# A change to a kernel

A Trainium2 kernel in raw Bass. Each change is traced through the code before it is run; then its result is given, and at the end why.

## The kernel

This version passes the check below. Parts that the changes do not touch are left out, as marked.

~~~python
TW = 128
def build(nc, t):
    import concourse.bass as bass
    from concourse import mybir
    from concourse.alu_op_type import AluOpType as ALU
    from contextlib import ExitStack, contextmanager
    F32, U32, I32 = mybir.dt.float32, mybir.dt.uint32, mybir.dt.int32
    ACT = mybir.ActivationFunctionType
    AX = mybir.AxisListType.X
    ds = bass.ds
    P = 128
    B, L, D = t["x"].shape
    NT = B * L // P
    TG = 4
    NG = NT // TG
    GPB = NG // B
    GW = TG * P
    KB = D // P
    DI = t["out_proj"].shape[0]
    IB = DI // P
    NH = 8
    HD = DI // NH
    NS = 64
    TAPS = 4
    XB = IB + 2
    F = t["fc"].shape[1]
    FB = F // P
    AH, DK = 16, 16
    S2 = t["ctxT"].shape[2]
    KT = S2 // 2
    E, _, H = t["Wup"].shape
    HB = H // P
    NTOK = B * L
    SUB = TW // P
    ROWS = NTOK + TW
    MT = 80
    RW = D + 1 + E
    EPS = 1e-5
    NEG = -3.4028234663852886e38
    with ExitStack() as ctx:
        def sb(name, shape, dt=F32):
            return ctx.enter_context(nc.sbuf_tensor(name, shape, dt))
        def sem(name):
            return ctx.enter_context(nc.semaphore(name))
        ps = ctx.enter_context(nc.psum_tensor("ps", [P, 8, 512], F32))
        X = sb("X", [P, NT, D])
        HR = sb("HR", [P, NT, D])
        consts = sb("consts", [P, 4, P])
        ident, upto, after, ones = (consts[:, i, :] for i in range(4))
# ... lines 50 to 53 left out
        rowv = sb("rowv", [P, t["rows"].shape[0]])
        r1 = sb("r1", [P, 4096])
        r2 = sb("r2", [P, 4096])
        EP = t["in_proj"].shape[1]
# ... lines 58 to 64 left out
        wq, wk, wv, wo = (sb(n, [P, KB, D]) for n in ("wq", "wk", "wv", "wo"))
        ctxT = sb("ctxT", [P, KB, B * S2])
        kbd = sb("kbd", [P, KB, B, 8 * S2])
        vone = sb("vone", [P, 2, B, AH, DK + 1])
        qmask_i = sb("qmask_i", [P, L // P, S2], I32)
        qmask = qmask_i[:, :, :].bitcast(F32)
        kmask_i = sb("kmask_i", [P, B, S2], I32)
        kmask = kmask_i[:, :, :].bitcast(F32)
        wg = sb("wg", [P, KB, E])
        bdn = sb("bdn", [E, D])
        CO = {"ln1w": 0, "ln1b": 2, "ln2w": 4, "ln2b": 6, "fcb": 8, "bq": 16, "bk": 18, "normw": 20,
              "convw": 24, "convb": 24 + XB * TAPS}
        RO = {"dtb": 0, "alog": 8, "dpar": 16, "projb": 16 + DI, "bo": 16 + DI + D, "bv": 16 + DI + 2 * D, "tri": 16 + DI + 3 * D,
              "tstart": 16 + DI + 3 * D + E * E}
        slots = nc.dram_tensor("slots", [E * ROWS, RW], F32, kind="Internal").ap()
        def col(name, i):
            return colv[:, CO[name] + i:CO[name] + i + 1]
        st = sb("st", [P, NT, 6])
        mean = sb("mean", [P, NT])
        var = sb("var", [P, NT])
        std = sb("std", [P, NT])
        rstd = sb("rstd", [P, NT])
# ... lines 87 to 89 left out
        nrm = sb("nrm", [P, TG, D])
        nT = sb("nT", [P, KB, GW])
# ... lines 92 to 98 left out
        SCR = 11136
        scr = sb("scr", [P, SCR])
        at = [0]
        def cut(n):
            at[0] += n
            assert at[0] <= SCR, at
            return scr[:, at[0] - n:at[0]]
# ... lines 106 to 118 left out
        qT = cut(KB * GW).rearrange("p (k n) -> p k n", k=KB)
        sc = [cut(4 * S2).rearrange("p (h n) -> p h n", h=4) for _ in range(2)]
        pr = [cut(4 * S2).rearrange("p (h n) -> p h n", h=4) for _ in range(2)]
        pT = [cut(8 * P).rearrange("p (h n) -> p h n", h=8) for _ in range(2)]
        cx = cut(D)
        cxT = cut(KB * P).rearrange("p (k n) -> p k n", k=KB)
        yT = sb("yT", [P, IB, P])
        sq = sb("sq", [P, DI])
        mk = [sb(f"mk{i}", [P, S2]) for i in range(2)]
        kTs = sb("kTs", [P, B * S2])
        small = {n: sb("s_" + n, [P, TG, NH]) for n in
                 ("raw", "abs", "e", "w", "lw", "wm", "eq", "den", "q", "dt", "a")}
# ... lines 131 to 136 left out
        smx = [sb(f"smx{i}", [P, 4]) for i in range(2)]
        rsum = sb("rsum", [P, AH])
# ... lines 139 to 177 left out
        dve_pad, pool_pad, act_pad, pe_pad, sp_pad = (sem(n) for n in ("dve_pad", "pool_pad", "act_pad", "pe_pad", "sp_pad"))
        dve_names = ("ln_var n_ready nT_ready dt_abs dt_w a_ready conv_done xdt_ready gm_ready w_ready y1_ready "
                     "state_ready yg_ready rms_var h_done wout_ready "
                     "b_var b_n b_nT b_res "
                     "k_flat kv_ready c_var c_n c_q c_sc pT_hi cx_ready c_out c_max "
                     "d_var d_n d_nT d_lg d_shift sel_ready pos_ready cw_ready cwT_ready d_bias tab_ready xT_ready meta_ready y_ready aneg_in").split()
        pe_names = ("nT_ps dt_ps x_ps z_ps c_ps xT_ps bg_ps seg_ps off_ps st_ps y_ps yT_ps op_ps "
                    "b_nT_ps b_up_ps b_dn_ps k_ps v_ps c_nT_ps q_ps sc_ps pT_ps ctx_ps cxT_ps co_ps "
                    "d_nT_ps lg_ps pos_ps cwT_ps db_ps t_ps u_ps dn_ps").split()
        act_names = ("ln_std dt_e dt_lw x_ev x_act z_act c_exp xs_ready e_ready ss_ready rms_std yT_ready "
                     "b_std b_gel c_std p_ready pT_lo cxT_ready d_std d_exp d_gel aneg_exp").split()
        pool_names = "aU_ready xsD_ready xw_ready sdec_ready y1d_ready b_x c_sub rows_gone y_gone".split()
        S = {n: sem(n) for n in dve_names + pe_names + act_names + pool_names}
        def bank(i, n=512):
            return ps[:, i, 0:n]
        def heads(ap):
            return ap.rearrange("p (h n) -> p h n", h=NH)
        def over(ap, n):
            return ap.unsqueeze(2).to_broadcast([ap.shape[0], ap.shape[1], n])
        @contextmanager
        def batch_groups(eng):
            with eng.Fori(0, B) as b:
                with eng.Fori(0, GPB) as gi:
                    yield b, gi, eng.snap(b * GPB + gi)
        def load_expert(eng, e, s):
            for dst, src in ((wup[s], t["Wup"].rearrange("e (k p) f -> e p k f", p=P)),
                             (wdn[s], t["Wdown"].rearrange("e (k p) d -> e p k d", p=P)),
                             (bup[s][:, :], t["bup"])):
                eng.dma_start(dst, src[ds(e, 1)].squeeze(0)).then_inc(exp_in[s], 16)
        block = ctx.enter_context(nc.Block())
        @block.sync
        def _(sp):
# ... lines 210 to 229 left out
            assert len(att) == 9
            sp.wait_ge(S["h_done"], NT + 1)
            sp.wait_ge(S["b_dn_ps"], NT + 1)
            load_expert(sp, 0, 0)
            acc = t["out"].rearrange("(t p) d -> p t d", p=P)
# ... lines 235 to 245 left out
            def read_tile(k):
                at_row = sp.value_load(tiletab[0:1, ds(k, 1)], min_val=0, max_val=E * ROWS - TW)
                sp.wait_ge(S["t_ps"], k + 1)
                sp.wait_ge(S["meta_ready"], k + 1)
                sp.sem_inc(sp_pad, 1)
                sp.dma_start(xt, slots[ds(at_row, TW), :].rearrange("(r p) n -> p r n", p=P)).then_inc(xt_in, 16)
            def feed(e, s, another):
                first = sp.value_load(tab[0:1, ds(E + e, 1)], min_val=0, max_val=60)
                tiles = sp.value_load(tab[0:1, ds(e, 1)], min_val=1, max_val=NTOK // TW)
                read_tile(first + 1)
                if another:
                    sp.wait_ge(S["dn_ps"], first * SUB + 1)
                    sp.sem_inc(sp_pad, 1)
                    load_expert(sp, e + 1, 1 - s)
                with sp.Fori(1, tiles) as j:
                    read_tile(sp.snap(first + j) + 1)
# ... lines 262 to 268 left out
        def _(dve):
            n = [0]
            def c(ins):
                n[0] += 1
                ins.then_inc(dve_step, 1)
            def f():
                dve.wait_ge(dve_step, n[0])
            def restart():
                if n[0]:
                    f()
                dve.sem_clear(dve_step)
                n[0] = 0
            TT, TS, STT = dve.tensor_tensor, dve.tensor_scalar, dve.scalar_tensor_tensor
            def moments(a, m):
                s = slice(a, a + m)
                c(TT(la[:, s], st[:, s, 1], st[:, s, 4], ALU.add))
                c(TT(lb[:, s], st[:, s, 1], st[:, s, 4], ALU.subtract))
                c(TT(lc[:, s], st[:, s, 2], st[:, s, 5], ALU.add))
                f()
                c(TS(mean[:, s], la[:, s], 0.5, None, ALU.mult))
                c(STT(var[:, s], lb[:, s], 0.25, lb[:, s], ALU.mult, ALU.mult))
                c(TS(lc[:, s], lc[:, s], 1.0 / D, EPS, ALU.mult, ALU.add))
                f()
                return TT(var[:, s], lc[:, s], var[:, s], ALU.add)
# ... lines 293 to 385 left out
                    def before(j):
                        s = j % 2
                        i = TG * g + j
                        dve.wait_ge(S["xs_ready"], i + 1 + 1)
                        TT(heads(xdt[s]), heads(xs[s]), over(small["dt"][:, j, :], HD), ALU.mult).then_inc(S["xdt_ready"], 1)
                        dve.wait_ge(S["bg_ps"], i + 1 + 1)
                        c(dve.tensor_copy(bst[s], ps[:, 5, 0:NS]))
                        TT(gm[s], ps[:, 5, P:2 * P], upto, ALU.mult).then_inc(S["gm_ready"], 1)
# ... lines 394 to 429 left out
            with dve.Fori(0, NG) as g:
# ... lines 431 to 433 left out
                f()
                moments(0, TG).then_inc(S["b_var"], 1)
                dve.wait_ge(S["b_std"], g + 1 + 1)
                c(dve.reciprocal(rstd[:, 0:TG], std[:, 0:TG]))
                f()
                dve.wait_ge(S["b_nT_ps"], KB * g + 1)
                for j in range(TG):
                    i = TG * g + j
                    ins = TS(nrm[:, j, :], HR[:, ds(i, 1), :].squeeze(1), mean[:, j:j + 1], rstd[:, j:j + 1],
                             ALU.subtract, ALU.mult)
                    c(ins) if j < TG - 1 else ins.then_inc(S["b_n"], 1)
                for k in range(KB):
                    dve.wait_ge(S["b_nT_ps"], KB * g + k + 1 + 1)
                    TS(nT[:, k, :], bank(k), col("ln2w", k), col("ln2b", k), ALU.mult, ALU.add).then_inc(S["b_nT"], 1)
                for j in range(TG):
                    i = TG * g + j
                    hr = HR[:, ds(i, 1), :].squeeze(1)
                    dve.wait_ge(S["b_dn_ps"], i + 1 + 1)
                    c(TT(hr, hr, ps[:, 6 + j % 2, 0:D], ALU.add))
                    f()
                    TT(hr, hr, rowv[:, RO["projb"]:RO["projb"] + D], ALU.add).then_inc(S["b_res"], 1)
                restart()
            dve.wait_ge(att_in, 9 * 16)
            for k in range(KB):
                dve.wait_ge(S["k_ps"], k + 1 + 1)
                c(TS(kTs[:, :], ps[:, k, 0:B * S2], col("bk", k), None, ALU.add))
                f()
# ... lines 461 to 466 left out
            for kt in range(2):
                for b in range(B):
                    u = kt * B + b
                    dve.wait_ge(S["v_ps"], u + 1 + 1)
                    c(TT(vone[0:KT, kt, b, :, 0:DK], ps[0:KT, 2 + u, 0:D].rearrange("p (h n) -> p h n", h=AH),
                         rowv[0:KT, RO["bv"]:RO["bv"] + D].rearrange("p (h n) -> p h n", h=AH), ALU.add))
            c(TS(qmask, qmask_i[:, :, :], 1, NEG, ALU.is_equal, ALU.mult))
            TS(kmask, kmask_i[:, :, :], 1, NEG, ALU.is_equal, ALU.mult).then_inc(S["kv_ready"], 1)
            restart()
            dve.wait_ge(S["b_x"], NT + 1)
            with batch_groups(dve) as (b, gi, g):
                for j in range(TG):
                    i = TG * g + j
                    c(dve.bn_stats(st[:, j, :], X[:, ds(i, 1), :].squeeze(1)))
                f()
                moments(0, TG).then_inc(S["c_var"], 1)
                dve.wait_ge(S["c_std"], g + 1 + 1)
                c(dve.reciprocal(rstd[:, 0:TG], std[:, 0:TG]))
                f()
                dve.wait_ge(S["c_nT_ps"], KB * g + 1)
                for j in range(TG):
                    i = TG * g + j
                    ins = TS(nrm[:, j, :], X[:, ds(i, 1), :].squeeze(1), mean[:, j:j + 1], rstd[:, j:j + 1],
                             ALU.subtract, ALU.mult)
                    c(ins) if j < TG - 1 else ins.then_inc(S["c_n"], 1)
                for k in range(KB):
                    dve.wait_ge(S["c_nT_ps"], KB * g + k + 1 + 1)
                    ins = dve.tensor_copy(nT[:, k, :], bank(k))
                    ins.then_inc(S["c_q"], 1)
                for k in range(KB):
                    dve.wait_ge(S["q_ps"], KB * g + k + 1 + 1)
                    TS(qT[:, k, :], bank(2 + k), col("bq", k), 1.0 / DK ** 0.5, ALU.add, ALU.mult).then_inc(S["c_q"], 1)
                def scores(u):
                    s = u % 2
                    j = u // 4
                    i = TG * g + j
                    if u % 4 == 0:
                        c(TT(mk[j % 2][:, :], qmask[:, ds(gi * TG + j, 1), :].squeeze(1),
                             kmask[:, ds(b, 1), :].squeeze(1), ALU.min))
                        f()
                    dve.wait_ge(S["sc_ps"], 16 * g + u + 1 + 1)
                    TT(sc[s].rearrange("p (c h) n -> p c h n", c=2),
                       ps[:, 2 + 2 * s:4 + 2 * s, 0:2 * S2].rearrange("p c (h n) -> p c h n", h=2),
                       mk[j % 2][:, :].unsqueeze(1).unsqueeze(1).to_broadcast([P, 2, 2, S2]), ALU.add).then_inc(S["c_sc"], 1)
                    dve.wait_ge(S["c_sc"], 16 * g + u + 1 + 1)
                    dve.tensor_reduce(smx[s][:, :], sc[s], AX, ALU.max).then_inc(S["c_max"], 1)
                def turned(u):
                    s = u % 2
                    dve.wait_ge(S["pT_ps"], 16 * g + u + 1 + 1)
                    dve.tensor_copy(pT[s][0:KT, 4:8, :], ps[0:KT, 7, :].rearrange("p (h n) -> p h n", h=4)).then_inc(S["pT_hi"], 1)
                def normalise(j):
                    i = TG * g + j
                    dve.wait_ge(S["ctx_ps"], i + 1 + 1)
                    acc = ps[:, 1, 0:AH * (DK + 1)].rearrange("p (h n) -> p h n", h=AH)
                    c(dve.reciprocal(rsum[:, :], acc[:, :, DK]))
                    f()
                    TT(cx.rearrange("p (h n) -> p h n", h=AH), acc[:, :, 0:DK], over(rsum[:, :], DK), ALU.mult).then_inc(S["cx_ready"], 1)
                def output(j):
                    i = TG * g + j
                    xr = X[:, ds(i, 1), :].squeeze(1)
                    dve.wait_ge(S["co_ps"], i + 1 + 1)
                    c(TT(xr, xr, ps[:, 0, D:2 * D], ALU.add))
                    f()
                    TT(xr, xr, rowv[:, RO["bo"]:RO["bo"] + D], ALU.add).then_inc(S["c_out"], 1)
                scores(0)
                for u in range(16):
                    if u + 1 < 16:
                        scores(u + 1)
                    turned(u)
                    if u % 4 == 3:
                        normalise(u // 4)
                        output(u // 4)
                dve.wait_ge(S["c_out"], TG * g + TG + 1)
                dve.sem_inc(dve_pad, 1)
                restart()
            c(dve.memset(padrow, 0.0))
            f()
            c(dve.tensor_copy(padrow[:, D:D + 1], tokid[:, NT:NT + 1]))
            c(dve.tensor_copy(run, rowv[:, RO["tstart"]:RO["tstart"] + E]))
            restart()
            with dve.Fori(0, NG) as g:
# ... lines 548 to 550 left out
                f()
                moments(0, TG).then_inc(S["d_var"], 1)
                dve.wait_ge(S["d_std"], g + 1 + 1)
                c(dve.reciprocal(rstd[:, 0:TG], std[:, 0:TG]))
                f()
# ... lines 556 to 558 left out
                for j in range(TG):
                    i = TG * g + j
                    ins = TS(rowx[:, j, 0:D], X[:, ds(i, 1), :].squeeze(1), mean[:, j:j + 1], rstd[:, j:j + 1],
                             ALU.subtract, ALU.mult)
                    c(ins) if j < TG - 1 else ins.then_inc(S["d_n"], 1)
                for k in range(KB):
                    dve.wait_ge(S["d_nT_ps"], KB * g + k + 1 + 1)
                    dve.tensor_copy(nT[:, k, :], bank(k)).then_inc(S["d_nT"], 1)
                dve.wait_ge(S["lg_ps"], g + 1 + 1)
                dve.tensor_copy(lg, ps[:, 2, 0:TG * E].rearrange("p (j e) -> p j e", j=TG)).then_inc(S["d_lg"], 1)
# ... lines 569 to 573 left out
                for j in range(TG):
                    c(dve.max_index(tix[:, j, :], top[:, j, :], lg[:, j, :]))
                TT(tsh, top[:, :, 0:3], top[:, :, 0:1].to_broadcast([P, TG, 3]), ALU.subtract).then_inc(S["d_shift"], 1)
                f()
                c(dve.tensor_copy(tixf, tix))
# ... lines 579 to 584 left out
                TT(sel, sel, oh[:, :, 2, :], ALU.add).then_inc(S["sel_ready"], 1)
                dve.wait_ge(S["d_exp"], g + 1 + 1)
                c(dve.tensor_reduce(tsum, tex, AX, ALU.add))
                f()
# ... lines 589 to 619 left out
            NK = NTOK // TW
# ... lines 621 to 655 left out
            def take_rows(k):
                dve.wait_ge(S["t_ps"], k + 1 + 1)
                dve.tensor_copy(xT, ps[:, 0, 0:KB * TW].rearrange("p (k n) -> p k n", k=KB)).then_inc(S["xT_ready"], 1)
            def take_meta(k):
                dve.tensor_copy(meta, xt[:, :, D:RW]).then_inc(S["meta_ready"], 1)
# ... lines 661 to 680 left out
        def _(act):
            A = act.activation
# ... lines 683 to 690 left out
            with act.Fori(0, NG) as g:
# ... lines 692 to 696 left out
                for k in range(XB):
                    pp = P if k < IB else NS
                    act.wait_ge(S["x_ps"], XB * g + k + 1 + 1)
                    A(pre[0:pp, k, TAPS - 1:TAPS - 1 + GW], ps[0:pp, k % 2, :], ACT.Copy).then_inc(S["x_ev"], 1)
                for j in range(TG):
                    act.wait_ge(S["z_ps"], TG * g + j + 1 + 1)
                    A(zs[:, j, :], bank(j % 2), ACT.Silu).then_inc(S["z_act"], 1)
                for k in range(XB):
                    pp = P if k < IB else NS
# ... lines 706 to 708 left out
                act.wait_ge(S["c_ps"], g + 1 + 1)
                A(cexp[:, :, :, :].rearrange("p a j h -> p (a j h)"), bank(7, 3 * TG * NH), ACT.Exp).then_inc(S["c_exp"], 1)
                def before(j):
                    s = j % 2
                    i = TG * g + j
                    act.wait_ge(S["xT_ps"], i + 1 + 1)
                    A(xs[s], bank(4), ACT.Copy).then_inc(S["xs_ready"], 1)
                    act.wait_ge(S["seg_ps"], i + 1 + 1)
                    A(wgt[s].rearrange("p (c h) n -> p c (h n)", c=2), ps[:, 2:4, :], ACT.Exp).then_inc(S["e_ready"], 1)
                def after_(j):
                    i = TG * g + j
                    act.wait_ge(S["yg_ready"], i + 1 + 1)
                    act.wait_ge(S["ss_ready"], i + 1)
                    A(sq[:, :], ygat[:, j, :], ACT.Square, accum_out=ss[:, j:j + 1]).then_inc(S["ss_ready"], 1)
# ... lines 723 to 727 left out
                act.wait_ge(S["rms_var"], g + 1 + 1)
                A(sstd[:, :], sv[:, :], ACT.Sqrt).then_inc(S["rms_std"], 1)
                for j in range(TG):
                    i = TG * g + j
                    act.wait_ge(S["yT_ps"], i + 1 + 1)
                    A(yT[:, :, :].rearrange("p k n -> p (k n)"), bank(1 + 6 * (j % 2)), ACT.Copy).then_inc(S["yT_ready"], 1)
            with act.Fori(0, NG) as g:
                act.wait_ge(S["b_var"], g + 1 + 1)
                A(std[:, 0:TG], var[:, 0:TG], ACT.Sqrt).then_inc(S["b_std"], 1)
                act.wait_ge(S["b_dn_ps"], TG * g + 1)
                for m in range(FB):
                    act.wait_ge(S["b_up_ps"], FB * g + m + 1 + 1)
                    A(gT[:, m, :], bank(2 + m % 4), ACT.Gelu, bias=col("fcb", m)).then_inc(S["b_gel"], 1)
            with act.Fori(0, NG) as g:
                act.wait_ge(S["c_var"], g + 1 + 1)
                A(std[:, 0:TG], var[:, 0:TG], ACT.Sqrt).then_inc(S["c_std"], 1)
                for u in range(16):
                    s = u % 2
                    act.wait_ge(S["c_sub"], 16 * g + u + 1 + 1)
                    A(pr[s], sc[s], ACT.Exp).then_inc(S["p_ready"], 1)
                    act.wait_ge(S["pT_ps"], 16 * g + u + 1 + 1)
                    A(pT[s][0:KT, 0:4, :].rearrange("p h n -> p (h n)"), ps[0:KT, 6, :], ACT.Copy).then_inc(S["pT_lo"], 1)
                    if u % 4 == 3:
                        i = TG * g + u // 4
                        act.wait_ge(S["cxT_ps"], i + 1 + 1)
                        A(cxT.rearrange("p k n -> p (k n)"), ps[:, 0, 0:D], ACT.Copy).then_inc(S["cxT_ready"], 1)
            with act.Fori(0, NG) as g:
                act.wait_ge(S["d_var"], g + 1 + 1)
                A(std[:, 0:TG], var[:, 0:TG], ACT.Sqrt).then_inc(S["d_std"], 1)
                act.wait_ge(S["d_shift"], g + 1 + 1)
                A(tex[:, :, :], tsh[:, :, :], ACT.Exp).then_inc(S["d_exp"], 1)
            act.wait_ge(S["tab_ready"], 1 + 1)
            def hidden(e, s, ep):
                first = act.value_load(tab[0:1, ds(E + e, 1)], min_val=0, max_val=60)
                tiles = act.value_load(tab[0:1, ds(e, 1)], min_val=1, max_val=NTOK // TW)
                act.wait_ge(exp_in[s], 3 * 16 * ep + 3 * 16)
                act.sem_inc(act_pad, 1)
                with act.Fori(0, tiles) as j:
                    k = act.snap(first + j)
                    act.wait_ge(S["dn_ps"], SUB * k + 1)
                    for m in range(HB):
                        act.wait_ge(S["u_ps"], HB * k + m + 1 + 1)
                        A(eT[:, m, :], bank(2 + m % 4, TW), ACT.Gelu, bias=bup[s][:, m:m + 1]).then_inc(S["d_gel"], 1)
            with act.Fori(0, E // 2) as ep:
                for s in range(2):
                    hidden(act.snap(2 * ep + s), s, ep)
        @block.gpsimd
        def _(pool):
            TT = pool.tensor_tensor
            for name in pool_names:
                pool.sem_inc(S[name], 1)
            with batch_groups(pool) as (b, _, g):
                def before(j):
# ... lines 781 to 784 left out
                    pool.wait_ge(S["seg_ps"], i + 1)
                    TT(aU, upto.unsqueeze(1).to_broadcast([P, NH, P]), over(small["a"][:, j, :], P), ALU.mult).then_inc(S["aU_ready"], 1)
                    pool.wait_ge(S["xs_ready"], i + 1 + 1)
                    TT(xsD[s], xs[s], rowv[:, RO["dpar"]:RO["dpar"] + DI], ALU.mult).then_inc(S["xsD_ready"], 1)
                    if j == 0:
                        pool.wait_ge(S["c_exp"], g + 1 + 1)
                    pool.wait_ge(S["xdt_ready"], i + 1 + 1)
                    TT(heads(xw[s]), heads(xdt[s]), over(cexp[:, 1, j, :], HD), ALU.mult).then_inc(S["xw_ready"], 1)
                def main(j):
                    s = j % 2
                    i = TG * g + j
                    pool.wait_ge(S["state_ready"], i + b + 1 + 1)
                    pool.wait_ge(S["off_ps"], i + 1 + 1)
                    TT(heads(sdec[0:NS, :]), heads(state[0:NS, :]), over(cexp[0:NS, 2, j, :], HD), ALU.mult).then_inc(S["sdec_ready"], 1)
                    pool.wait_ge(S["y1_ready"], i + 1 + 1)
                    pool.wait_ge(S["xsD_ready"], i + 1 + 1)
                    TT(y1, y1, xsD[s], ALU.add).then_inc(S["y1d_ready"], 1)
# ... lines 802 to 842 left out
        def _(pe):
# ... lines 844 to 847 left out
            def turn_group(ready, done, g, src=nrm):
                pe.wait_ge(S[ready], g + 1 + 1)
                for k in range(KB):
                    for j in range(TG):
                        ins = pe.transpose(ps[:, k, j * P:(j + 1) * P], src[:, j, k * P:(k + 1) * P], ident)
                    ins.then_inc(S[done], 1)
# ... lines 854 to 937 left out
            pe.wait_ge(mlp_in, 2 * 16)
            pe.wait_ge(S["h_done"], NT + 1)
            with pe.Fori(0, NG) as g:
                turn_group("b_n", "b_nT_ps", g)
                pe.wait_ge(S["b_nT"], KB * g + KB + 1)
                for m in range(FB):
                    pe.wait_ge(S["b_gel"], FB * g + max(m - 3, 0) + 1)
                    for k in range(KB):
                        ins = mm(bank(2 + m % 4), wfc[:, k, m * P:(m + 1) * P], nT[:, k, :], start=(k == 0), stop=(k == KB - 1))
                    ins.then_inc(S["b_up_ps"], 1)
                pe.wait_ge(S["b_gel"], FB * g + FB + 1)
                for j in range(TG):
                    i = TG * g + j
                    pe.wait_ge(S["b_res"], TG * g + max(j - 1, 0) + 1)
                    for m in range(FB):
                        ins = mm(ps[:, 6 + j % 2, 0:D], gT[:, m, j * P:(j + 1) * P], wproj[:, m, :], start=(m == 0), stop=(m == FB - 1))
                    ins.then_inc(S["b_dn_ps"], 1)
            pe.wait_ge(att_in, 9 * 16)
            pe.wait_ge(S["b_nT"], KB * NG + 1)
            for m in range(KB):
                for k in range(KB):
                    ins = mm(ps[:, m, 0:B * S2], wk[:, k, m * P:(m + 1) * P], ctxT[:, k, :], start=(k == 0), stop=(k == KB - 1))
                ins.then_inc(S["k_ps"], 1)
            for kt in range(2):
                for b in range(B):
                    for k in range(KB):
                        c0 = b * S2 + kt * KT
                        ins = mm(ps[0:KT, 2 + kt * B + b, 0:D], ctxT[:, k, c0:c0 + KT], wv[:, k, :], start=(k == 0), stop=(k == KB - 1))
                    ins.then_inc(S["v_ps"], 1)
            pe.wait_ge(S["kv_ready"], 1 + 1)
            with pe.Fori(0, B) as b:
                with pe.Fori(0, GPB) as gi:
                    g = pe.snap(b * GPB + gi)
                    pe.wait_ge(S["c_out"], TG * g + 1)
                    turn_group("c_n", "c_nT_ps", g)
                    for m in range(KB):
                        pe.wait_ge(S["c_q"], 2 * KB * g + KB + 1)
                        for k in range(KB):
                            ins = mm(bank(2 + m), wq[:, k, m * P:(m + 1) * P], nT[:, k, :], start=(k == 0), stop=(k == KB - 1))
                        ins.then_inc(S["q_ps"], 1)
                    pe.wait_ge(S["c_q"], 2 * KB * g + 2 * KB + 1)
                    def scores(u):
                        s, j, k, q = u % 2, u // 4, u % 4 // 2, u % 2
                        pe.wait_ge(S["c_sc"], 16 * g + max(u - 1, 0) + 1)
                        for r in range(2):
                            c0 = (4 * q + 2 * r) * S2
                            ins = mm(ps[:, 2 + 2 * s + r, 0:2 * S2], qT[:, k, j * P:(j + 1) * P],
                                     kbd[:, k, ds(b, 1), c0:c0 + 2 * S2].squeeze(1), start=True, stop=True)
                        ins.then_inc(S["sc_ps"], 1)
                    def values(u):
                        s, j, q = u % 2, u // 4, u % 4
                        pe.wait_ge(S["p_ready"], 16 * g + u + 1 + 1)
                        pe.wait_ge(S["pT_lo"], 16 * g + u + 1)
                        pe.wait_ge(S["pT_hi"], 16 * g + u + 1)
                        for h in range(4):
                            for kt in range(2):
                                w = 2 * h + kt
                                ins = pe.transpose(ps[0:KT, 6 + w // 4, (w % 4) * P:(w % 4 + 1) * P],
                                                   pr[s][:, h, kt * KT:(kt + 1) * KT], ident)
                        ins.then_inc(S["pT_ps"], 1)
                        pe.wait_ge(S["pT_lo"], 16 * g + u + 1 + 1)
                        pe.wait_ge(S["pT_hi"], 16 * g + u + 1 + 1)
                        if q == 0:
                            pe.wait_ge(S["cx_ready"], TG * g + j + 1)
                        for h in range(4):
                            hh = 4 * q + h
                            for kt in range(2):
                                ins = mm(ps[:, 1, hh * (DK + 1):(hh + 1) * (DK + 1)], pT[s][0:KT, 2 * h + kt, :],
                                         vone[0:KT, kt, ds(b, 1), hh, :].squeeze(1), start=(kt == 0), stop=(kt == 1))
                        if q == 3:
                            ins.then_inc(S["ctx_ps"], 1)
                    def output(j):
                        i = TG * g + j
                        pe.wait_ge(S["cx_ready"], i + 1 + 1)
                        pe.wait_ge(S["c_out"], i + 1)
                        for k in range(KB):
                            ins = pe.transpose(ps[:, 0, k * P:(k + 1) * P], cx[:, k * P:(k + 1) * P], ident)
                        ins.then_inc(S["cxT_ps"], 1)
                        pe.wait_ge(S["cxT_ready"], i + 1 + 1)
                        for k in range(KB):
                            ins = mm(ps[:, 0, D:2 * D], cxT[:, k, :], wo[:, k, :], start=(k == 0), stop=(k == KB - 1))
                        ins.then_inc(S["co_ps"], 1)
                    scores(0)
                    for u in range(16):
                        if u + 1 < 16:
                            scores(u + 1)
                        values(u)
                        if u % 4 == 3:
                            output(u // 4)
            pe.wait_ge(S["c_out"], NT + 1)
            with pe.Fori(0, NG) as g:
                turn_group("d_n", "d_nT_ps", g, rowx)
# ... lines 1030 to 1045 left out
                for j in range(TG):
                    pe.wait_ge(S["d_bias"], TG * g + max(j - 1, 0) + 1)
                    mm(ps[:, 5 + j % 2, 0:D], cwT[:, j, :], bdn[:, :], start=True, stop=True).then_inc(S["db_ps"], 1)
            def turn_tile(k):
                pe.wait_ge(xt_in, 16 * (k + 1))
                pe.wait_ge(S["xT_ready"], k + 1)
                for m in range(KB):
                    for r in range(SUB):
                        ins = pe.transpose(ps[:, 0, m * TW + r * P:m * TW + (r + 1) * P], xt[:, r, m * P:(m + 1) * P], ident)
                ins.then_inc(S["t_ps"], 1)
            pe.wait_ge(S["d_bias"], NT + 1)
            pe.wait_ge(S["tab_ready"], 1 + 1)
            turn_tile(0)
# ... lines 1059 to 1082 left out
def kernel(**inputs):
# ... lines 1084 to 1091 left out
    P = 128
    idx = np.arange(P)
    def cols(v):
        return v.reshape(-1, P).T
    def halves(v):
        out = np.zeros((P, v.shape[1]), v.dtype)
        out[:v.shape[0]] = v
        return out
# ... lines 1100 to 1128 left out
    t = {k: nc.dram_tensor("in_" + k, v.shape, mybir.dt.from_np(v.dtype), kind="ExternalInput").ap()
         for k, v in arrays.items()}
    t["out"] = nc.dram_tensor("out_x", (2048 + P, 256), mybir.dt.float32, kind="ExternalOutput").ap()
# ... lines 1132 to 1135 left out
~~~

## The check

Each version is built for the chip and then run in the instruction-level simulator with its race detector on. The run must end, and the outputs must be finite and agree with the reference within bounds. A version can fail by a data race, a semaphore race, a deadlock, NaN or inf, wrong values, a read of memory that it has not written, or a refusal by the build. The simulator fills memory that was never written with NaN and refuses most reads of bytes that still belong to an earlier tile.

## Change 1, to the kernel above

~~~diff
--- before.py
+++ after.py
@@ -124,7 +124,7 @@
         cxT = cut(KB * P).rearrange("p (k n) -> p k n", k=KB)
         yT = sb("yT", [P, IB, P])
         sq = sb("sq", [P, DI])
-        mk = [sb(f"mk{i}", [P, S2]) for i in range(2)]
+        mk = sb("mk", [P, S2])
         kTs = sb("kTs", [P, B * S2])
         small = {n: sb("s_" + n, [P, TG, NH]) for n in
                  ("raw", "abs", "e", "w", "lw", "wm", "eq", "den", "q", "dt", "a")}
@@ -179,13 +179,13 @@
         dve_names = ("ln_var n_ready nT_ready dt_abs dt_w a_ready conv_done xdt_ready gm_ready w_ready y1_ready "
                      "state_ready yg_ready rms_var h_done wout_ready "
                      "b_var b_n b_nT b_res "
-                     "k_flat kv_ready c_var c_n c_q c_sc pT_hi cx_ready c_out c_max "
+                     "kv_ready c_var c_n c_nT c_q c_sc cx_ready c_out c_max "
                      "d_var d_n d_nT d_lg d_shift sel_ready pos_ready cw_ready cwT_ready d_bias tab_ready xT_ready meta_ready y_ready aneg_in").split()
         pe_names = ("nT_ps dt_ps x_ps z_ps c_ps xT_ps bg_ps seg_ps off_ps st_ps y_ps yT_ps op_ps "
-                    "b_nT_ps b_up_ps b_dn_ps k_ps v_ps c_nT_ps q_ps sc_ps pT_ps ctx_ps cxT_ps co_ps "
+                    "b_nT_ps b_up_ps b_dn_ps k_ps v_ps c_nT_ps q_ps sc_ps pT_ps val_ps ctx_ps cxT_ps co_ps "
                     "d_nT_ps lg_ps pos_ps cwT_ps db_ps t_ps u_ps dn_ps").split()
         act_names = ("ln_std dt_e dt_lw x_ev x_act z_act c_exp xs_ready e_ready ss_ready rms_std yT_ready "
-                     "b_std b_gel c_std p_ready pT_lo cxT_ready d_std d_exp d_gel aneg_exp").split()
+                     "b_std b_gel c_std p_ready pT_ready cxT_ready d_std d_exp d_gel aneg_exp").split()
         pool_names = "aU_ready xsD_ready xw_ready sdec_ready y1d_ready b_x c_sub rows_gone y_gone".split()
         S = {n: sem(n) for n in dve_names + pe_names + act_names + pool_names}
         def bank(i, n=512):
@@ -473,72 +473,98 @@
             c(TS(qmask, qmask_i[:, :, :], 1, NEG, ALU.is_equal, ALU.mult))
             TS(kmask, kmask_i[:, :, :], 1, NEG, ALU.is_equal, ALU.mult).then_inc(S["kv_ready"], 1)
             restart()
-            dve.wait_ge(S["b_x"], NT + 1)
-            with batch_groups(dve) as (b, gi, g):
-                for j in range(TG):
-                    i = TG * g + j
-                    c(dve.bn_stats(st[:, j, :], X[:, ds(i, 1), :].squeeze(1)))
-                f()
-                moments(0, TG).then_inc(S["c_var"], 1)
-                dve.wait_ge(S["c_std"], g + 1 + 1)
-                c(dve.reciprocal(rstd[:, 0:TG], std[:, 0:TG]))
-                f()
+            with dve.Fori(0, NG) as g:
+                dve.wait_ge(S["b_x"], TG * g + TG + 1)
+                dve.sem_inc(dve_pad, 1)
+                for j in range(TG):
+                    c(dve.bn_stats(st[:, ds(TG * g + j, 1), :].squeeze(1), X[:, ds(TG * g + j, 1), :].squeeze(1)))
+                restart()
+            moments(0, NT).then_inc(S["c_var"], 1)
+            dve.wait_ge(S["c_std"], 1 + 1)
+            c(dve.reciprocal(rstd[:, :], std[:, :]))
+            f()
+            def att_norm(g, j):
+                i = TG * g + j
                 dve.wait_ge(S["c_nT_ps"], KB * g + 1)
-                for j in range(TG):
-                    i = TG * g + j
-                    ins = TS(nrm[:, j, :], X[:, ds(i, 1), :].squeeze(1), mean[:, j:j + 1], rstd[:, j:j + 1],
-                             ALU.subtract, ALU.mult)
-                    c(ins) if j < TG - 1 else ins.then_inc(S["c_n"], 1)
-                for k in range(KB):
-                    dve.wait_ge(S["c_nT_ps"], KB * g + k + 1 + 1)
-                    ins = dve.tensor_copy(nT[:, k, :], bank(k))
-                    ins.then_inc(S["c_q"], 1)
+                ins = TS(nrm[:, j, :], X[:, ds(i, 1), :].squeeze(1), mean[:, ds(i, 1)], rstd[:, ds(i, 1)],
+                         ALU.subtract, ALU.mult)
+                c(ins) if j < TG - 1 else ins.then_inc(S["c_n"], 1)
+            def att_turned(g, k):
+                dve.wait_ge(S["c_nT_ps"], KB * g + k + 1 + 1)
+                dve.tensor_copy(nT[:, k, :], bank(0)).then_inc(S["c_nT"], 1)
+            def att_query(g):
                 for k in range(KB):
                     dve.wait_ge(S["q_ps"], KB * g + k + 1 + 1)
                     TS(qT[:, k, :], bank(2 + k), col("bq", k), 1.0 / DK ** 0.5, ALU.add, ALU.mult).then_inc(S["c_q"], 1)
-                def scores(u):
-                    s = u % 2
-                    j = u // 4
-                    i = TG * g + j
-                    if u % 4 == 0:
-                        c(TT(mk[j % 2][:, :], qmask[:, ds(gi * TG + j, 1), :].squeeze(1),
-                             kmask[:, ds(b, 1), :].squeeze(1), ALU.min))
-                        f()
-                    dve.wait_ge(S["sc_ps"], 16 * g + u + 1 + 1)
-                    TT(sc[s].rearrange("p (c h) n -> p c h n", c=2),
-                       ps[:, 2 + 2 * s:4 + 2 * s, 0:2 * S2].rearrange("p c (h n) -> p c h n", h=2),
-                       mk[j % 2][:, :].unsqueeze(1).unsqueeze(1).to_broadcast([P, 2, 2, S2]), ALU.add).then_inc(S["c_sc"], 1)
-                    dve.wait_ge(S["c_sc"], 16 * g + u + 1 + 1)
-                    dve.tensor_reduce(smx[s][:, :], sc[s], AX, ALU.max).then_inc(S["c_max"], 1)
-                def turned(u):
-                    s = u % 2
-                    dve.wait_ge(S["pT_ps"], 16 * g + u + 1 + 1)
-                    dve.tensor_copy(pT[s][0:KT, 4:8, :], ps[0:KT, 7, :].rearrange("p (h n) -> p h n", h=4)).then_inc(S["pT_hi"], 1)
-                def normalise(j):
-                    i = TG * g + j
-                    dve.wait_ge(S["ctx_ps"], i + 1 + 1)
-                    acc = ps[:, 1, 0:AH * (DK + 1)].rearrange("p (h n) -> p h n", h=AH)
-                    c(dve.reciprocal(rsum[:, :], acc[:, :, DK]))
-                    f()
-                    TT(cx.rearrange("p (h n) -> p h n", h=AH), acc[:, :, 0:DK], over(rsum[:, :], DK), ALU.mult).then_inc(S["cx_ready"], 1)
-                def output(j):
-                    i = TG * g + j
-                    xr = X[:, ds(i, 1), :].squeeze(1)
-                    dve.wait_ge(S["co_ps"], i + 1 + 1)
-                    c(TT(xr, xr, ps[:, 0, D:2 * D], ALU.add))
-                    f()
-                    TT(xr, xr, rowv[:, RO["bo"]:RO["bo"] + D], ALU.add).then_inc(S["c_out"], 1)
-                scores(0)
+            def att_scores(g, u):
+                s = u % 2
+                if u % 4 == 0:
+                    c(TT(mk[:, :], qmask[:, ds((g % GPB) * TG + u // 4, 1), :].squeeze(1),
+                         kmask[:, ds(g // GPB, 1), :].squeeze(1), ALU.min))
+                    f()
+                dve.wait_ge(S["sc_ps"], 16 * g + u + 1 + 1)
+                if not (first_group(g) and u < 2):
+                    dve.wait_ge(S["p_ready"], 16 * g + u - 1 + 1)
+                TT(sc[s].rearrange("p (c h) n -> p c h n", c=2),
+                   ps[:, 2 + 2 * s:4 + 2 * s, 0:2 * S2].rearrange("p c (h n) -> p c h n", h=2),
+                   mk[:, :].unsqueeze(1).unsqueeze(1).to_broadcast([P, 2, 2, S2]), ALU.add).then_inc(S["c_sc"], 1)
+                dve.wait_ge(S["c_sc"], 16 * g + u + 1 + 1)
+                dve.sem_inc(dve_pad, 1)
+                dve.tensor_reduce(smx[s][:, :], sc[s], AX, ALU.max).then_inc(S["c_max"], 1)
+            def first_group(g):
+                return isinstance(g, int) and g == 0
+            def att_normalise(g, j):
+                dve.wait_ge(S["ctx_ps"], TG * g + j + 1 + 1)
+                dve.sem_inc(dve_pad, 1)
+                acc = ps[:, 1, 0:AH * (DK + 1)].rearrange("p (h n) -> p h n", h=AH)
+                c(dve.reciprocal(rsum[:, :], acc[:, :, DK]))
+                f()
+                TT(cx.rearrange("p (h n) -> p h n", h=AH), acc[:, :, 0:DK], over(rsum[:, :], DK), ALU.mult).then_inc(S["cx_ready"], 1)
+            def att_output(g, j):
+                i = TG * g + j
+                xr = X[:, ds(i, 1), :].squeeze(1)
+                dve.wait_ge(S["co_ps"], i + 1 + 1)
+                c(TT(xr, xr, ps[:, 0, D:2 * D], ALU.add))
+                f()
+                TT(xr, xr, rowv[:, RO["bo"]:RO["bo"] + D], ALU.add).then_inc(S["c_out"], 1)
+            def att_group(g, following):
                 for u in range(16):
-                    if u + 1 < 16:
-                        scores(u + 1)
-                    turned(u)
-                    if u % 4 == 3:
-                        normalise(u // 4)
-                        output(u // 4)
+                    if u % 4 == 1 and u > 4:
+                        att_normalise(g, u // 4 - 1)
+                    if following is not None:
+                        if u < 2:
+                            att_norm(following, 2 * u)
+                            att_norm(following, 2 * u + 1)
+                        if u == 4:
+                            att_turned(following, 0)
+                        if u == 9:
+                            att_turned(following, 1)
+                        if u == 14:
+                            att_query(following)
+                    if u % 4 == 3 and u > 4:
+                        att_output(g, u // 4 - 1)
+                    if u < 14:
+                        att_scores(g, u + 2)
+                if following is not None:
+                    att_scores(following, 0)
+                att_normalise(g, TG - 1)
+                if following is not None:
+                    att_scores(following, 1)
+                att_output(g, TG - 1)
                 dve.wait_ge(S["c_out"], TG * g + TG + 1)
                 dve.sem_inc(dve_pad, 1)
                 restart()
+            for j in range(TG):
+                att_norm(0, j)
+            for k in range(KB):
+                att_turned(0, k)
+            att_query(0)
+            for u in range(2):
+                att_scores(0, u)
+            restart()
+            with dve.Fori(0, NG - 1) as g:
+                att_group(g, dve.snap(g + 1))
+            att_group(NG - 1, None)
             c(dve.memset(padrow, 0.0))
             f()
             c(dve.tensor_copy(padrow[:, D:D + 1], tokid[:, NT:NT + 1]))
@@ -738,19 +764,33 @@
                 for m in range(FB):
                     act.wait_ge(S["b_up_ps"], FB * g + m + 1 + 1)
                     A(gT[:, m, :], bank(2 + m % 4), ACT.Gelu, bias=col("fcb", m)).then_inc(S["b_gel"], 1)
-            with act.Fori(0, NG) as g:
-                act.wait_ge(S["c_var"], g + 1 + 1)
-                A(std[:, 0:TG], var[:, 0:TG], ACT.Sqrt).then_inc(S["c_std"], 1)
+            act.wait_ge(S["c_var"], 1 + 1)
+            A(std[:, :], var[:, :], ACT.Sqrt).then_inc(S["c_std"], 1)
+            def att_exp(g, u):
+                s = u % 2
+                act.wait_ge(S["c_sub"], 16 * g + u + 1 + 1)
+                act.sem_inc(act_pad, 1)
+                A(pr[s], sc[s], ACT.Exp).then_inc(S["p_ready"], 1)
+            def att_group(g, following):
                 for u in range(16):
-                    s = u % 2
-                    act.wait_ge(S["c_sub"], 16 * g + u + 1 + 1)
-                    A(pr[s], sc[s], ACT.Exp).then_inc(S["p_ready"], 1)
                     act.wait_ge(S["pT_ps"], 16 * g + u + 1 + 1)
-                    A(pT[s][0:KT, 0:4, :].rearrange("p h n -> p (h n)"), ps[0:KT, 6, :], ACT.Copy).then_inc(S["pT_lo"], 1)
-                    if u % 4 == 3:
-                        i = TG * g + u // 4
-                        act.wait_ge(S["cxT_ps"], i + 1 + 1)
-                        A(cxT.rearrange("p k n -> p (k n)"), ps[:, 0, 0:D], ACT.Copy).then_inc(S["cxT_ready"], 1)
+                    A(pT[u % 2][0:KT, :, :].rearrange("p (c h) n -> p c (h n)", c=2), ps[0:KT, 6:8, :], ACT.Copy).then_inc(S["pT_ready"], 1)
+                    if u % 4 == 1 and u > 4:
+                        att_turn(g, u // 4 - 1)
+                    if u < 14:
+                        att_exp(g, u + 2)
+                att_turn(g, TG - 1)
+                if following is not None:
+                    for u in range(2):
+                        att_exp(following, u)
+            def att_turn(g, j):
+                act.wait_ge(S["cxT_ps"], TG * g + j + 1 + 1)
+                A(cxT.rearrange("p k n -> p (k n)"), ps[:, 0, 0:D], ACT.Copy).then_inc(S["cxT_ready"], 1)
+            for u in range(2):
+                att_exp(0, u)
+            with act.Fori(0, NG - 1) as g:
+                att_group(g, act.snap(g + 1))
+            att_group(NG - 1, None)
             with act.Fori(0, NG) as g:
                 act.wait_ge(S["d_var"], g + 1 + 1)
                 A(std[:, 0:TG], var[:, 0:TG], ACT.Sqrt).then_inc(S["d_std"], 1)
@@ -964,66 +1004,103 @@
                         c0 = b * S2 + kt * KT
                         ins = mm(ps[0:KT, 2 + kt * B + b, 0:D], ctxT[:, k, c0:c0 + KT], wv[:, k, :], start=(k == 0), stop=(k == KB - 1))
                     ins.then_inc(S["v_ps"], 1)
+            def att_turn(g, k):
+                pe.wait_ge(S["c_n"], g + 1 + 1)
+                if isinstance(g, int):
+                    if k == 1:
+                        pe.wait_ge(S["c_nT"], 1 + 1)
+                else:
+                    pe.wait_ge(S["c_out"], TG * (g - 1) + k + 1)
+                for j in range(TG):
+                    ins = pe.transpose(ps[:, 0, j * P:(j + 1) * P], nrm[:, j, k * P:(k + 1) * P], ident)
+                ins.then_inc(S["c_nT_ps"], 1)
+            def att_query(g):
+                pe.wait_ge(S["c_nT"], KB * g + KB + 1)
+                for m in range(KB):
+                    for k in range(KB):
+                        ins = mm(bank(2 + m), wq[:, k, m * P:(m + 1) * P], nT[:, k, :], start=(k == 0), stop=(k == KB - 1))
+                    ins.then_inc(S["q_ps"], 1)
+            def att_scores(g, u):
+                s, j, k, q = u % 2, u // 4, u % 4 // 2, u % 2
+                if u < 2:
+                    pe.wait_ge(S["c_q"], KB * g + KB + 1)
+                if not (isinstance(g, int) and u < 2):
+                    pe.wait_ge(S["c_sc"], 16 * g + u - 1 + 1)
+                for r in range(2):
+                    c0 = (4 * q + 2 * r) * S2
+                    ins = mm(ps[:, 2 + 2 * s + r, 0:2 * S2], qT[:, k, j * P:(j + 1) * P],
+                             kbd[:, k, ds(g // GPB, 1), c0:c0 + 2 * S2].squeeze(1), start=True, stop=True)
+                ins.then_inc(S["sc_ps"], 1)
+            def att_weights(g, u):
+                s = u % 2
+                pe.wait_ge(S["p_ready"], 16 * g + u + 1 + 1)
+                pe.wait_ge(S["pT_ready"], 16 * g + u + 1)
+                for h in range(4):
+                    for kt in range(2):
+                        w = 2 * h + kt
+                        ins = pe.transpose(ps[0:KT, 6 + w // 4, (w % 4) * P:(w % 4 + 1) * P],
+                                           pr[s][:, h, kt * KT:(kt + 1) * KT], ident)
+                ins.then_inc(S["pT_ps"], 1)
+            def att_values(g, u):
+                s, j, q = u % 2, u // 4, u % 4
+                pe.wait_ge(S["pT_ready"], 16 * g + u + 1 + 1)
+                if q == 0:
+                    pe.wait_ge(S["cx_ready"], TG * g + j + 1)
+                for h in range(4):
+                    hh = 4 * q + h
+                    for kt in range(2):
+                        ins = mm(ps[:, 1, hh * (DK + 1):(hh + 1) * (DK + 1)], pT[s][0:KT, 2 * h + kt, :],
+                                 vone[0:KT, kt, ds(g // GPB, 1), hh, :].squeeze(1), start=(kt == 0), stop=(kt == 1))
+                ins.then_inc(S["val_ps"], 1) if q < 3 else ins.then_inc(S["ctx_ps"], 1)
+            def att_context(g, j, following):
+                i = TG * g + j
+                if following is not None and j < KB:
+                    pe.wait_ge(S["c_nT"], KB * following + j + 1 + 1)
+                pe.wait_ge(S["cx_ready"], i + 1 + 1)
+                pe.wait_ge(S["c_out"], i + 1)
+                for k in range(KB):
+                    ins = pe.transpose(ps[:, 0, k * P:(k + 1) * P], cx[:, k * P:(k + 1) * P], ident)
+                ins.then_inc(S["cxT_ps"], 1)
+            def att_output(g, j):
+                i = TG * g + j
+                pe.wait_ge(S["cxT_ready"], i + 1 + 1)
+                for k in range(KB):
+                    ins = mm(ps[:, 0, D:2 * D], cxT[:, k, :], wo[:, k, :], start=(k == 0), stop=(k == KB - 1))
+                ins.then_inc(S["co_ps"], 1)
+            def att_group(g, following):
+                for u in range(16):
+                    if u < 14:
+                        att_scores(g, u + 2)
+                    elif u == 14 and following is not None:
+                        pe.wait_ge(S["c_sc"], 16 * g + 14 + 1 + 1)
+                        att_query(following)
+                    att_weights(g, u)
+                    if u > 0:
+                        att_values(g, u - 1)
+                    if following is not None and u == 3:
+                        att_turn(following, 0)
+                    if following is not None and u == 8:
+                        att_turn(following, 1)
+                    if u % 4 == 1 and u > 4:
+                        att_context(g, u // 4 - 1, following)
+                    if u % 4 == 2 and u > 4:
+                        att_output(g, u // 4 - 1)
+                if following is not None:
+                    att_scores(following, 0)
+                att_values(g, 15)
+                if following is not None:
+                    att_scores(following, 1)
+                att_context(g, TG - 1, following)
+                att_output(g, TG - 1)
+            for k in range(KB):
+                att_turn(0, k)
+            att_query(0)
             pe.wait_ge(S["kv_ready"], 1 + 1)
-            with pe.Fori(0, B) as b:
-                with pe.Fori(0, GPB) as gi:
-                    g = pe.snap(b * GPB + gi)
-                    pe.wait_ge(S["c_out"], TG * g + 1)
-                    turn_group("c_n", "c_nT_ps", g)
-                    for m in range(KB):
-                        pe.wait_ge(S["c_q"], 2 * KB * g + KB + 1)
-                        for k in range(KB):
-                            ins = mm(bank(2 + m), wq[:, k, m * P:(m + 1) * P], nT[:, k, :], start=(k == 0), stop=(k == KB - 1))
-                        ins.then_inc(S["q_ps"], 1)
-                    pe.wait_ge(S["c_q"], 2 * KB * g + 2 * KB + 1)
-                    def scores(u):
-                        s, j, k, q = u % 2, u // 4, u % 4 // 2, u % 2
-                        pe.wait_ge(S["c_sc"], 16 * g + max(u - 1, 0) + 1)
-                        for r in range(2):
-                            c0 = (4 * q + 2 * r) * S2
-                            ins = mm(ps[:, 2 + 2 * s + r, 0:2 * S2], qT[:, k, j * P:(j + 1) * P],
-                                     kbd[:, k, ds(b, 1), c0:c0 + 2 * S2].squeeze(1), start=True, stop=True)
-                        ins.then_inc(S["sc_ps"], 1)
-                    def values(u):
-                        s, j, q = u % 2, u // 4, u % 4
-                        pe.wait_ge(S["p_ready"], 16 * g + u + 1 + 1)
-                        pe.wait_ge(S["pT_lo"], 16 * g + u + 1)
-                        pe.wait_ge(S["pT_hi"], 16 * g + u + 1)
-                        for h in range(4):
-                            for kt in range(2):
-                                w = 2 * h + kt
-                                ins = pe.transpose(ps[0:KT, 6 + w // 4, (w % 4) * P:(w % 4 + 1) * P],
-                                                   pr[s][:, h, kt * KT:(kt + 1) * KT], ident)
-                        ins.then_inc(S["pT_ps"], 1)
-                        pe.wait_ge(S["pT_lo"], 16 * g + u + 1 + 1)
-                        pe.wait_ge(S["pT_hi"], 16 * g + u + 1 + 1)
-                        if q == 0:
-                            pe.wait_ge(S["cx_ready"], TG * g + j + 1)
-                        for h in range(4):
-                            hh = 4 * q + h
-                            for kt in range(2):
-                                ins = mm(ps[:, 1, hh * (DK + 1):(hh + 1) * (DK + 1)], pT[s][0:KT, 2 * h + kt, :],
-                                         vone[0:KT, kt, ds(b, 1), hh, :].squeeze(1), start=(kt == 0), stop=(kt == 1))
-                        if q == 3:
-                            ins.then_inc(S["ctx_ps"], 1)
-                    def output(j):
-                        i = TG * g + j
-                        pe.wait_ge(S["cx_ready"], i + 1 + 1)
-                        pe.wait_ge(S["c_out"], i + 1)
-                        for k in range(KB):
-                            ins = pe.transpose(ps[:, 0, k * P:(k + 1) * P], cx[:, k * P:(k + 1) * P], ident)
-                        ins.then_inc(S["cxT_ps"], 1)
-                        pe.wait_ge(S["cxT_ready"], i + 1 + 1)
-                        for k in range(KB):
-                            ins = mm(ps[:, 0, D:2 * D], cxT[:, k, :], wo[:, k, :], start=(k == 0), stop=(k == KB - 1))
-                        ins.then_inc(S["co_ps"], 1)
-                    scores(0)
-                    for u in range(16):
-                        if u + 1 < 16:
-                            scores(u + 1)
-                        values(u)
-                        if u % 4 == 3:
-                            output(u // 4)
+            for u in range(2):
+                att_scores(0, u)
+            with pe.Fori(0, NG - 1) as g:
+                att_group(g, pe.snap(g + 1))
+            att_group(NG - 1, None)
             pe.wait_ge(S["c_out"], NT + 1)
             with pe.Fori(0, NG) as g:
                 turn_group("d_n", "d_nT_ps", g, rowx)
~~~

### Trace

1. Hunks, in the diff's order.
 - `mk` shrinks from two [P, S2] tensors to one.
 - Semaphores: `k_flat`, `pT_hi` and `pT_lo` leave. `c_nT`, `val_ps` and `pT_ready` enter, so the total is unchanged.
 - DVE: statistics for all NT=16 tiles up front (`st`, `mean`, `var`, `std`, `rstd`). Attention becomes a pipeline over `g` with `following`. It touches `nrm`, `nT`, `qT`, `sc`, `smx`, `cx`, X and banks 0-5.
 - ACT: one Sqrt, exps running two units ahead, one copy of banks 6 and 7 to `pT`, and `cxT` one tile late.
 - PE: both turns go through bank 0, queries for the next group at u=14, scores two ahead, values one behind, context and output delayed.

2. Sizes. The output has 2048 token rows plus a pad, so NT=16, NG=4, TG=4. D=256 gives KB=2. `v_ps` banks are `2 + kt * B + b`. `st`, `mean`, `var`, `std` and `rstd` are NT wide as declared. The widths of `la`, `lb` and `lc` are in left-out lines. So are Pool's attention loop and any use of `k_flat` in lines 461-466; none is guessed at.

3. Statistics. Is X ready per group? `dve.wait_ge(S["b_x"], TG * g + TG + 1)` asks for 5, 9, 13, 17 with the initial 1 included, and the last equals the old NT + 1. `restart()` waits for the four bn_stats before `moments(0, NT)`. `c_var` reaches 2 once, ACT waits for 2, `c_std` reaches 2, DVE waits for 2. `mean` is complete by the second `f()`, and `f()` after the reciprocal covers `rstd`. The full-width `std` is written only from the full `var`.

4. Prologue banks. PE `att_turn(0, 0)` waits `c_n` >= 2. DVE raises that after its reads of banks 0, 1 and 2-5 for k and v, which `restart()` waited for. `att_turn(0, 1)` reuses bank 0 behind `c_nT` >= 2, the first copy done. `att_query(0)` waits `c_nT` >= 3 and writes banks 2 and 3. Scores (0,0) wait `c_q` >= 3, when both bank reads are over, and `kv_ready` precedes the first use of `kbd`.

5. Scores. PE unit u waits `c_sc` >= 16g+u, which is u-1 units of the group finished, through u-2: exactly the previous owner of its bank pair. DVE unit u waits `p_ready` >= 16g+u, so the exp of u-2 has left `sc[s]`; Pool's subtraction and its read of `smx[s]` precede that exp. For g=0, u=0,1 there is no predecessor. At u=2 in the loop the threshold is 2, one exp. The single `mk` is read and rewritten only on DVE; each add into `sc` is awaited through `c_sc` before the next mask is made, so it is safe.

6. `pr` and `pT`. ACT writes `pr[s]` for u+2 after `pT_ps` says unit u is transposed. Does the ACT copy of u overwrite `pT[s]` while values(u-2) reads it? PE issues values(u-2) in iteration u-1, before weights(u). The Trainium skill's TensorE page says matmuls start and complete in program order, so `pT_ps` of u covers it. At a group edge values(g,14) and (g,15) both precede weights(g+1,0). Banks 6 and 7 are rewritten after `pT_ready` >= 16g+u+1, the copy of u-1. The ACT view is [KT, 2, 512] on both sides, one fp32 PSUM input, legal. `val_ps` is only incremented.

7. Bank 0, middle trip g=1, following=2.
 - u=3: turn(2,0) waits `c_out` >= 5: group 0 outputs all done.
 - DVE copies at its u=4. Context(1,0) at PE u=5 waits `c_nT` >= 4+0+2=6, that copy.
 - Output(1,0) at PE u=6, DVE adds at its u=7, `c_out` becomes 6.
 - u=8: turn(2,1) waits `4 * (2 - 1) + 1 + 1` = 6, satisfied by that add. DVE copies at u=9; context(1,1) at PE u=9 waits `c_nT` >= 7.
 - Contexts 2 and 3 wait `c_out` >= i+1. Output writes columns D:2D only after `cxT_ready`. No overlap is left.

8. Bank 1 and `cx`. values(4j) waits `cx_ready` >= TG*g+j+1, so normalise(j-1) has read the bank. Normalise(1) at DVE u=9 overwrites `cx` after output(0) at u=7 waited `co_ps`, which follows the context transposes. The same holds for 13 after 11, and for the tail after 15. `cxT` is rewritten behind `cxT_ps`, later than the previous output matmul.

9. Queries for the next group. PE at u=14 waits `c_sc` >= 16g+16, units 0 to 14 read, so banks 2 and 3 are free; unit 15 sits in 4 and 5. Is `qT` overwritten under scores(15)? That matmul was issued at u=13, before the query matmuls whose `q_ps` DVE waits on; completion is in order. `nT` is next written after a later `c_nT_ps`. Score(following,0) waits `c_q` >= 2*following+3 and `c_sc` >= 16*following; score 1 waits one more, unit 15 read.

10. Deadlock walk.
 - DVE u=0,1: norms for following, needing `c_nT_ps` of the present group, met. DVE u=4 needs PE u=3, which needs weights(3) and `pT_ready` of 2: exp(3) is at ACT u=1 and its score at DVE u=1.
 - DVE u=5 normalise(0) needs values(3) at PE u=4. PE values(4) at u=5 needs it back; DVE's work before it needs only scores(6) from PE u=4.
 - ACT u=5 waits context(0) from PE u=5, which needs normalise(0), present. PE u=6 then needs `cxT_ready`, given at ACT u=5, and exp(6), issued at ACT u=4.
 - DVE u=7 waits output(0), PE u=6; PE u=7 needs score 7, done at DVE u=5.
 - DVE u=14 needs `q_ps`, PE u=14, which needs score 14 from DVE u=12. DVE u=15 needs output(2) at PE u=14, with `cxT` from ACT u=13.
 - Tail: PE scores(f,0), values(15), scores(f,1), context, output. DVE scores(f,0), normalise(3), scores(f,1), output(3). `p_ready` for scores(f,1) is exp(15), at ACT u=13. Then ACT does the last turn and the two exps. No cycle.
 - Last group, g=3 as an int: same counts without following; `c_out` ends at 17, which the next phase waits for.

11. Counts and expressions. In the last group `isinstance(g, int) and u < 2` is not met, since those units come from the loop. `first_group` is true only for the prologue. `g // GPB` and `g % GPB` on a register are new forms; the Trainium skill does not say whether they lower. With g 0 to 3 they give the right batch and tile values. `dve_step` is cleared only after `f()`.

12. Weighing. No printed wait is short and no bank has two owners. The riskiest access is bank 0 shared by turn, context and output, closed by `pe.wait_ge(S["c_nT"], KB * following + j + 1 + 1)` together with the `c_out` wait in `att_turn`. Residual risk sits in the unseen Pool loop, the scratch widths and register division. The version is expected to pass.

Verdict before the run: it passes the check (chance of passing: 80 in 100).

### Result

The version passed the check.

## Why change 1 passed

A near version failed with a data race:

~~~text
PsumBankConflict: PSUM bank conflict (core 0): PE WRITE(ps) and the earlier DVE READ(ps) both use PSUM bank 0, partitions 0-31, and nothing orders them: the earlier instruction is DVE instruction #596 and engine PE is only synchronized with DVE instructions through #595.
Prior Instruction I-1415 : DVE TensorCopy wait:S[c_nT_ps]>=R[DVE_tmp_1412] out=[dt.float32@nT_set+512:[[1024, 128], [1, 512]]] in=[dt.float32@ps_set:[[4096, 128], [1, 512]]]  update:S[c_nT]++1
[cut]
~~~

From that version to this one:

~~~diff
--- before.py
+++ after.py
@@ -1007,6 +1007,9 @@
             def att_turn(g, k):
                 pe.wait_ge(S["c_n"], g + 1 + 1)
-                if not (isinstance(g, int) and k == 0):
-                    pe.wait_ge(S["c_nT"], KB * g + k + 1) if isinstance(g, int) else pe.wait_ge(S["c_out"], TG * g - TG * (1 - k) - k * (TG - 1) + 1)
+                if isinstance(g, int):
+                    if k == 1:
+                        pe.wait_ge(S["c_nT"], 1 + 1)
+                else:
+                    pe.wait_ge(S["c_out"], TG * (g - 1) + k + 1)
                 for j in range(TG):
                     ins = pe.transpose(ps[:, 0, j * P:(j + 1) * P], nrm[:, j, k * P:(k + 1) * P], ident)
@@ -1050,6 +1053,8 @@
                                  vone[0:KT, kt, ds(g // GPB, 1), hh, :].squeeze(1), start=(kt == 0), stop=(kt == 1))
                 ins.then_inc(S["val_ps"], 1) if q < 3 else ins.then_inc(S["ctx_ps"], 1)
-            def att_context(g, j):
+            def att_context(g, j, following):
                 i = TG * g + j
+                if following is not None and j < KB:
+                    pe.wait_ge(S["c_nT"], KB * following + j + 1 + 1)
                 pe.wait_ge(S["cx_ready"], i + 1 + 1)
                 pe.wait_ge(S["c_out"], i + 1)
@@ -1078,5 +1083,5 @@
                         att_turn(following, 1)
                     if u % 4 == 1 and u > 4:
-                        att_context(g, u // 4 - 1)
+                        att_context(g, u // 4 - 1, following)
                     if u % 4 == 2 and u > 4:
                         att_output(g, u // 4 - 1)
@@ -1086,5 +1091,5 @@
                 if following is not None:
                     att_scores(following, 1)
-                att_context(g, TG - 1)
+                att_context(g, TG - 1, following)
                 att_output(g, TG - 1)
             for k in range(KB):
~~~

The weak place is PSUM bank 0, which the next group's turn, its DVE copy, the context transposes and the output matmul all share.

At DVE `u=9` the order is `att_normalise(g, 1)`, then `att_turned(following, 1)`. The normalise raises `cx_ready`, the semaphore that PE's `att_context(g, 1)` waits on at its own `u=9`. Its other wait, `c_out >= i + 1`, was met by DVE's `att_output(g, 0)` at `u=7`. Neither covers the later copy out of bank 0. `pe.wait_ge(S["c_nT"], KB * following + j + 1 + 1)` does: for `g=1`, `following=2`, `j=1` it asks for 7, the count that copy raises.

The near version lacked that wait. Its message names a DVE TensorCopy of bank 0 into `nT_set+512`, the `k=1` half. PE was synchronized through #595, likely the normalise multiply, and the copy is #596. The PE write is likely the context transpose. For `j=0` the copy at `u=4` precedes the normalise at `u=5`, so `cx_ready` already covered it.

The rewritten `att_turn` wait gives the same numbers in both versions.

The deciding rule is in the message: two engines on one bank need an order. The PSUM page of the Trainium skill says such a collision on one bank and quadrant is a hardware error.

The trace in hindsight. The forecast was right. Steps 7 and 12 decided it: they put the `c_nT` wait before the context transposes, with thresholds 6 and 7, and named bank 0 as the riskiest access. Both numbers recount correctly. Step 7 did not say that `cx_ready` is raised just before the `k=1` copy, which is why that wait is needed for `j=1`. The pass settles in the simulator the doubts about the unseen Pool loop, the widths of `la`, `lb` and `lc`, and `g // GPB` on a register. Step 4's banks 2-5 and step 11's batch values rested on B=2, whose value is not printed.

To carry over. When a software pipeline makes two chains share a PSUM bank, list the consumer engine's instructions in order. Check that the producer's wait is raised at or after the last read of that bank, not by the instruction just before it.
